# Scaling of the rejected-expert mask in the top-1 expert phase

A Trainium2 kernel in raw Bass, reviewed for correctness before it was run.

## The reference

~~~python
import numpy as np
import jax
import jax.numpy as jnp
def _softmax(x, axis=-1):
    return jax.nn.softmax(x, axis=axis)
def _gelu(x):
    return jax.nn.gelu(x, approximate=True)
def _silu(x):
    return jax.nn.silu(x)
def _sigmoid(x):
    return jax.nn.sigmoid(x)
def _layernorm(x, axis=-1, eps=1e-05):
    m = jnp.mean(x, axis=axis, keepdims=True)
    v = jnp.var(x, axis=axis, keepdims=True)
    return (x - m) / jnp.sqrt(v + eps)
def _scatter_add(tgt, idx, src, axis=0):
    return tgt.at[idx].add(src)
def _segment_sum(src, seg, n):
    return jax.ops.segment_sum(src, seg, n)
kernel_name = 'mk_macaron_d2_jaxref_r8_de8af8'
def setup_inputs(seed: int=0):
    np.random.seed(seed)
    _w = jnp.asarray
    def _L0_attn_setup():
        import jax, jax.numpy as jnp
        import numpy as np
        B, TT, C, H, T = (4, 512, 128, 16, 128)
        K = C // H
        HEAD_DIV = 8.0
        EPS = 1e-05
        LAYER_ID, N_LAYER = (12, 24)
        key = jax.random.key(seed)
        ks = jax.random.split(key, 8)
        r01 = LAYER_ID / (N_LAYER - 1)
        r1a0 = 1.0 - LAYER_ID / N_LAYER
        ddd = (jnp.arange(C, dtype=jnp.float32) / C).reshape(1, 1, C)
        h = jnp.arange(H, dtype=jnp.float32)
        scale = 0.02
        return {'xq': jax.random.normal(ks[0], (B, TT, C), jnp.float32), 'time_mix_k': ddd ** r1a0, 'time_mix_v': ddd ** r1a0 + 0.3 * r01, 'time_mix_r': ddd ** (0.5 * r1a0), 'time_mix_g': ddd ** (0.5 * r1a0), 'time_decay': -8.0 + 7.0 * (h / (H - 1)) ** (0.7 + 1.3 * r01), 'time_faaaa': r01 * (1.0 - h / (H - 1)), 'W_r': jax.random.normal(ks[1], (C, C), jnp.float32) * scale, 'W_k': jax.random.normal(ks[2], (C, C), jnp.float32) * scale, 'W_v': jax.random.normal(ks[3], (C, C), jnp.float32) * scale, 'W_g': jax.random.normal(ks[4], (C, C), jnp.float32) * scale, 'W_o': jax.random.normal(ks[5], (C, C), jnp.float32) * scale, 'ln_w': jnp.ones((C,), jnp.float32), 'ln_b': jnp.zeros((C,), jnp.float32)}
    _L0_attn_in = _L0_attn_setup()
    def _L0_ffn_setup():
        import jax, jax.numpy as jnp
        import numpy as np
        B, S, H = (2, 128, 128)
        E, F = (8, 512)
        GATE_TEMP = 0.1
        key = jax.random.key(seed)
        ks = jax.random.split(key, 6)
        s_h = 1.0 / np.sqrt(H)
        s_f = 1.0 / np.sqrt(F)
        return {'hidden_states': jax.random.normal(ks[0], (B, S, H), dtype=jnp.float32), 'w_router': jax.random.normal(ks[1], (H, E), dtype=jnp.float32) * s_h, 'w_gating': jax.random.normal(ks[2], (H, E), dtype=jnp.float32) * s_h, 'w_gate': jax.random.normal(ks[3], (E, H, F), dtype=jnp.float32) * s_h, 'w_up': jax.random.normal(ks[4], (E, H, F), dtype=jnp.float32) * s_h, 'w_down': jax.random.normal(ks[5], (E, F, H), dtype=jnp.float32) * s_f}
    _L0_ffn_in = _L0_ffn_setup()
    def _L1_attn_setup():
        import jax, jax.numpy as jnp
        import numpy as np
        D_MODEL = 128
        NUM_HEADS = 16
        D_K = D_MODEL // NUM_HEADS
        B, S = (4, 256)
        key = jax.random.key(seed)
        k1, k2, k3 = jax.random.split(key, 3)
        x = jax.random.normal(k1, (B, S, D_MODEL), dtype=jnp.float32)
        w_qkv = jax.random.normal(k2, (3, NUM_HEADS, D_K, D_MODEL), dtype=jnp.float32) / np.sqrt(D_MODEL)
        w_o = jax.random.normal(k3, (D_MODEL, D_MODEL), dtype=jnp.float32) / np.sqrt(D_MODEL)
        return {'x': x, 'w_qkv': w_qkv, 'w_o': w_o}
    _L1_attn_in = _L1_attn_setup()
    def _L1_ffn_setup():
        import jax, jax.numpy as jnp
        import numpy as np
        B, S, D, E = (2, 256, 128, 8)
        key = jax.random.key(seed)
        ks = jax.random.split(key, 5)
        x = jax.random.normal(ks[0], (B, S, D), dtype=jnp.float32)
        router_w = jax.random.normal(ks[1], (E, D), dtype=jnp.float32) * 0.02
        router_b = jnp.zeros((E,), dtype=jnp.float32)
        expert_w = jax.random.normal(ks[2], (E, D, D), dtype=jnp.float32) * 0.02
        expert_b = jnp.zeros((E, D), dtype=jnp.float32)
        return {'x': x, 'router_w': router_w, 'router_b': router_b, 'expert_w': expert_w, 'expert_b': expert_b}
    _L1_ffn_in = _L1_ffn_setup()
    _d = {'L0_attn_xq': _L0_attn_in['xq'], 'L0_attn_time_mix_k': _L0_attn_in['time_mix_k'], 'L0_attn_time_mix_v': _L0_attn_in['time_mix_v'], 'L0_attn_time_mix_r': _L0_attn_in['time_mix_r'], 'L0_attn_time_mix_g': _L0_attn_in['time_mix_g'], 'L0_attn_time_decay': _L0_attn_in['time_decay'], 'L0_attn_time_faaaa': _L0_attn_in['time_faaaa'], 'L0_attn_W_r': _L0_attn_in['W_r'], 'L0_attn_W_k': _L0_attn_in['W_k'], 'L0_attn_W_v': _L0_attn_in['W_v'], 'L0_attn_W_g': _L0_attn_in['W_g'], 'L0_attn_W_o': _L0_attn_in['W_o'], 'L0_attn_ln_w': _L0_attn_in['ln_w'], 'L0_attn_ln_b': _L0_attn_in['ln_b'], 'L0_ffn_w_router': _L0_ffn_in['w_router'], 'L0_ffn_w_gating': _L0_ffn_in['w_gating'], 'L0_ffn_w_gate': _L0_ffn_in['w_gate'], 'L0_ffn_w_up': _L0_ffn_in['w_up'], 'L0_ffn_w_down': _L0_ffn_in['w_down'], 'L1_attn_w_qkv': _L1_attn_in['w_qkv'], 'L1_attn_w_o': _L1_attn_in['w_o'], 'L1_ffn_router_w': _L1_ffn_in['router_w'], 'L1_ffn_router_b': _L1_ffn_in['router_b'], 'L1_ffn_expert_w': _L1_ffn_in['expert_w'], 'L1_ffn_expert_b': _L1_ffn_in['expert_b']}
    _x0 = _d['L0_attn_xq']
    _d['L0_attn_xq'] = jax.random.normal(jax.random.fold_in(jax.random.key(seed), 1), (8, 512, 128), dtype=_x0.dtype)
    del _x0
    return _d
def reference(L0_attn_xq, L0_attn_time_mix_k, L0_attn_time_mix_v, L0_attn_time_mix_r, L0_attn_time_mix_g, L0_attn_time_decay, L0_attn_time_faaaa, L0_attn_W_r, L0_attn_W_k, L0_attn_W_v, L0_attn_W_g, L0_attn_W_o, L0_attn_ln_w, L0_attn_ln_b, L0_ffn_w_router, L0_ffn_w_gating, L0_ffn_w_gate, L0_ffn_w_up, L0_ffn_w_down, L1_attn_w_qkv, L1_attn_w_o, L1_ffn_router_w, L1_ffn_router_b, L1_ffn_expert_w, L1_ffn_expert_b):
    def _L0_attn_ref(xq, time_mix_k, time_mix_v, time_mix_r, time_mix_g, time_decay, time_faaaa, W_r, W_k, W_v, W_g, W_o, ln_w, ln_b):
        import jax, jax.numpy as jnp
        import numpy as np
        B, TT, C, H, T = (4, 512, 128, 16, 128)
        K = C // H
        HEAD_DIV = 8.0
        EPS = 1e-05
        LAYER_ID, N_LAYER = (12, 24)
        x = xq
        B_, TT_, C_ = x.shape
        N = TT_ // T
        xx = jnp.pad(x, ((0, 0), (1, 0), (0, 0)))[:, :-1]
        xr = x * time_mix_r + xx * (1 - time_mix_r)
        xk = x * time_mix_k + xx * (1 - time_mix_k)
        xv = x * time_mix_v + xx * (1 - time_mix_v)
        xg = x * time_mix_g + xx * (1 - time_mix_g)
        r = (xr @ W_r.T).reshape(B_, TT_, H, K).transpose(0, 2, 1, 3)
        k = (xk @ W_k.T).reshape(B_, TT_, H, K).transpose(0, 2, 1, 3)
        v = (xv @ W_v.T).reshape(B_, TT_, H, K).transpose(0, 2, 1, 3)
        g = jax.nn.silu(xg @ W_g.T)
        decay = jnp.exp(-jnp.exp(time_decay))
        u = time_faaaa
        ws = decay ** T
        i_idx = jnp.arange(T)
        wb = decay[:, None] ** i_idx
        wk = decay[:, None] ** (T - 1 - i_idx)
        diff = i_idx[:, None] - i_idx[None, :]
        pw = decay[:, None, None] ** jnp.maximum(diff - 1, 0)
        w_mat = jnp.where(diff > 0, pw, 0.0) + jnp.eye(T, dtype=x.dtype) * u[:, None, None]
        rc = r.reshape(B_, H, N, T, K).transpose(2, 0, 1, 3, 4)
        kc = k.reshape(B_, H, N, T, K).transpose(2, 0, 1, 3, 4)
        vc = v.reshape(B_, H, N, T, K).transpose(2, 0, 1, 3, 4)
        s0 = jnp.zeros((B_, H, K, K), x.dtype)
        def step(s, chunk):
            rr, kk, vv = chunk
            att = jnp.einsum('bhik,bhjk->bhij', rr, kk) * w_mat
            out = att @ vv + jnp.einsum('bhik,bhkv->bhiv', rr, s) * wb[None, :, :, None]
            s_new = ws[None, :, None, None] * s + jnp.einsum('bhjk,bhjv->bhkv', kk * wk[None, :, :, None], vv)
            return (s_new, out)
        _, xo = jax.lax.scan(step, s0, (rc, kc, vc))
        xo = xo.transpose(1, 0, 3, 2, 4).reshape(B_, TT_, H, K)
        y = xo / HEAD_DIV
        mu = y.mean(-1, keepdims=True)
        var = y.var(-1, keepdims=True)
        y = (y - mu) / jnp.sqrt(var + EPS)
        y = y * ln_w.reshape(H, K) + ln_b.reshape(H, K)
        y = y.reshape(B_, TT_, C_)
        return y * g @ W_o.T
    def _L0_ffn_ref(hidden_states, w_router, w_gating, w_gate, w_up, w_down):
        import jax, jax.numpy as jnp
        import numpy as np
        B, S, H = (2, 128, 128)
        E, F = (8, 512)
        GATE_TEMP = 0.1
        x = hidden_states
        router_probs = jax.nn.softmax(jnp.einsum('bsh,he->bse', x, w_router), axis=-1)
        gate_weights = jax.nn.softmax(jnp.einsum('bsh,he->bse', x, w_gating) / GATE_TEMP, axis=-1)
        g = jnp.einsum('bsh,ehf->ebsf', x, w_gate)
        u = jnp.einsum('bsh,ehf->ebsf', x, w_up)
        h = jax.nn.silu(g) * u
        expert_out = jnp.einsum('ebsf,efh->ebsh', h, w_down)
        cw = router_probs * gate_weights
        cw = cw / (jnp.sum(cw, axis=-1, keepdims=True) + 1e-09)
        out = jnp.einsum('ebsh,bse->bsh', expert_out, cw)
        return out
    def _L1_attn_ref(x, w_qkv, w_o):
        import jax, jax.numpy as jnp
        import numpy as np
        D_MODEL = 128
        NUM_HEADS = 16
        D_K = D_MODEL // NUM_HEADS
        B, S = (4, 256)
        seq_len = x.shape[-2]
        d_k = w_qkv.shape[-2]
        qkv = jnp.einsum('bsm,qhkm->qbhsk', x, w_qkv)
        Q, K, V = (qkv[0], qkv[1], qkv[2])
        scores = jnp.einsum('bhsk,bhtk->bhst', Q, K) / jnp.sqrt(jnp.asarray(d_k, x.dtype))
        causal = jnp.tril(jnp.ones((seq_len, seq_len), dtype=bool))
        scores = jnp.where(causal, scores, -jnp.inf)
        probs = jax.nn.softmax(scores, axis=-1)
        attn = jnp.einsum('bhst,bhtk->bhsk', probs, V)
        b, h, s, k = attn.shape
        attn_cat = jnp.transpose(attn, (0, 2, 1, 3)).reshape(b, s, h * k)
        return jnp.einsum('bsd,md->bsm', attn_cat, w_o)
    def _L1_ffn_ref(x, router_w, router_b, expert_w, expert_b):
        import jax, jax.numpy as jnp
        import numpy as np
        B, S, D, E = (2, 256, 128, 8)
        logits = jnp.einsum('bsd,ed->bse', x, router_w) + router_b
        probs = jax.nn.softmax(logits, axis=-1)
        weights = jnp.max(probs, axis=-1)
        top1 = jnp.argmax(probs, axis=-1)
        y_all = jnp.einsum('bsd,eod->bseo', x, expert_w) + expert_b
        y = jnp.take_along_axis(y_all, top1[:, :, None, None], axis=2)[:, :, 0, :]
        out = y * weights[:, :, None]
        return out
    x = L0_attn_xq
    x = x + 0.5 * _L0_ffn_ref(_layernorm(x, axis=-1), L0_ffn_w_router, L0_ffn_w_gating, L0_ffn_w_gate, L0_ffn_w_up, L0_ffn_w_down)
    x = x + _L0_attn_ref(_layernorm(x, axis=-1), L0_attn_time_mix_k, L0_attn_time_mix_v, L0_attn_time_mix_r, L0_attn_time_mix_g, L0_attn_time_decay, L0_attn_time_faaaa, L0_attn_W_r, L0_attn_W_k, L0_attn_W_v, L0_attn_W_g, L0_attn_W_o, L0_attn_ln_w, L0_attn_ln_b)
    x = x + 0.5 * _L0_ffn_ref(_layernorm(x, axis=-1), L0_ffn_w_router, L0_ffn_w_gating, L0_ffn_w_gate, L0_ffn_w_up, L0_ffn_w_down)
    x = x + 0.5 * _L1_ffn_ref(_layernorm(x, axis=-1), L1_ffn_router_w, L1_ffn_router_b, L1_ffn_expert_w, L1_ffn_expert_b)
    x = x + _L1_attn_ref(_layernorm(x, axis=-1), L1_attn_w_qkv, L1_attn_w_o)
    x = x + 0.5 * _L1_ffn_ref(_layernorm(x, axis=-1), L1_ffn_router_w, L1_ffn_router_b, L1_ffn_expert_w, L1_ffn_expert_b)
    return x
_drawn_inputs = setup_inputs
def setup_inputs(seed=0):
    import zlib
    import numpy as np
    out = dict(_drawn_inputs(seed))
    spreads = {'L0_attn_ln_w': (1.0, 0.6),
     'L0_attn_ln_b': (0.0, 0.8),
     'L1_ffn_router_b': (0.0, 0.291),
     'L1_ffn_expert_b': (0.0, 0.509)}
    factors = {'L0_attn_time_mix_k': 5.936,
     'L0_attn_time_mix_v': 6.916,
     'L0_attn_time_mix_r': 6.074,
     'L0_attn_time_mix_g': 6.757,
     'L0_attn_time_decay': 3.972,
     'L0_attn_time_faaaa': 8.0}
    for name, (base, spread) in spreads.items():
        noise = np.random.default_rng([zlib.crc32(name.encode()), seed]).standard_normal(out[name].shape)
        drawn = base * np.exp(spread * noise) if base else spread * noise
        out[name] = jnp.asarray(drawn.astype(out[name].dtype))
    for name, factor in factors.items():
        out[name] = (out[name] * factor).astype(out[name].dtype)
    return out
~~~

## The kernel before

This version produced NaN or inf:

~~~text
NonfiniteError: scratch has 546 nonfinite elements, 13.330078125%
~~~

Parts that the change does not touch are left out, as marked.

~~~python
from contextlib import ExitStack
import concourse.bass as bass
import numpy as np
from concourse import mybir
F32 = mybir.dt.float32
F16 = mybir.dt.float16
BF16 = mybir.dt.bfloat16
ALU = mybir.AluOpType
ACT = mybir.ActivationFunctionType
AX_X = mybir.AxisListType.X
ds = bass.ds
P = 128
BANK = 512
LN_EPS = 1e-5
GN_EPS = 1e-5
HEAD_DIV = 8.0
GATE_TEMP = 0.1
W_UP = 2.0 ** 6
W_DOWN = 1.0 / W_UP
E_OUT = 2.0 ** 14
E_PUSH = 2.0 ** 16 - 2.0 ** 12
E_GROUP = 32
M_UP = 2.0 ** 12
M_DOWN = 1.0 / M_UP
NEG_BIG = -1e30
EXP_CAP = 1e30
NB, S, C = 8, 512, 128
SUB = S // P
NS = NB * SUB
E, F = 8, 512
H, K = 16, 8
NG, HG = 4, 4
GC = HG * K
HR = P // HG
PARTS = 4
MAX_ROW = PARTS - 1
FC = F // P
CHUNKS = E * FC
AHEAD = 3
HSLOTS = 4
LEAD = 2 * SUB
XPAD = 16
XW = S + XPAD
R_SCALE = float(1.0 / np.sqrt(np.float32(K)))
PHASES = ("F", "R", "F", "E", "M", "E")
def columns(parts):
    at, out = 0, {}
    for name, n in parts:
        out[name] = (at, n)
        at += n
    return out, at
LIN, LIN_N = columns([("mixed", 4 * C), ("wo_r", C), ("experts", E * C), ("router", E), ("q", C), ("k", C), ("v", C), ("wo_m", C)])
COL, COL_N = columns([("mix", 4), ("decay_row", 1), ("ln_w", 1), ("ln_b", 1), ("decay", H), ("bonus", H)])
CON, CON_N = columns([("ident", P), ("logit_scale", LEAD * 2 * E), ("distance", P), ("later", P), ("position", P), ("to_end", 1),
                      ("head_mean", P), ("head_mean16", H), ("same_head", P), ("rev_index", SUB * E), ("row_head", HG), ("max_row", 1),
                      ("v_head", HG * C)])
HALF, HALF_N = columns([("ident", P), ("ones", P), ("k_hi", NG * P), ("k_lo", NG * P),
                        ("q_hi", NG * P), ("q_lo", NG * P), ("pick_expert", E * P)])
HALF_LOADED, EXPERT_ROWS = HALF["k_hi"][0], HALF["pick_expert"][0]
BIG, BIG_N = columns([("ident", P), ("keys_after", P), ("queries_before", P)])
def build(nc, x, ffn_router, ffn_w, lin, col, bias, con, half, big, out):
    with ExitStack() as ctx:
        def sb(name, cols, dt=F32):
            return ctx.enter_context(nc.sbuf_tensor(name, [P, cols], dt))
        def sem(name):
            return ctx.enter_context(nc.semaphore(name))
        psum = ctx.enter_context(nc.psum_tensor("psum", [P, 8 * BANK], F32))
        def bank(i, a=0, b=BANK):
            return psum[:, i * BANK + a:i * BANK + b]
        x_tok = sb("x_tok", NS * C)
        x_hi = sb("x_hi", NB * XW, F16)
        x_lo = sb("x_lo", NB * XW, F16)
        con_sb = sb("con_sb", CON_N)
        half_sb = sb("half_sb", HALF_LOADED, F16)
        big_sb = sb("big_sb", BIG_N, BF16)
        col_sb = sb("col_sb", COL_N)
        neg_half = sb("neg_half", SUB * H)
        e_const = sb("e_const", 2 * E)
        raw = sb("raw", LIN_N + E * C + E)
        bias_raw = raw[:, LIN_N:LIN_N + E * C + E]
        ffn_g = [sb(f"ffn_gate_{h}", E * F, F16) for h in ("hi", "lo")]
        ffn_u = [sb(f"ffn_up_{h}", E * F, F16) for h in ("hi", "lo")]
        ffn_d = [sb(f"ffn_down_{h}", E * F, F16) for h in ("hi", "lo")]
        fr_w = [sb(f"fr_{h}", 2 * E, F16) for h in ("hi", "lo")]
        fr_raw = sb("fr_raw", 2 * E)
        ln_stat = sb("ln_stat", SUB * 6)
        ln_mv = sb("ln_mv", SUB * 2)
        ln_var = sb("ln_var", SUB)
        ln_rstd = sb("ln_rstd", SUB)
        minus = sb("minus", P, F16)[:]
        x_norm = sb("x_norm", S)
        SCRATCH = 25928
        scratch = sb("scratch", SCRATCH + S)
        x_halves = scratch[:, SCRATCH:SCRATCH + S].bitcast(F16)
        place, limit = [0], [SCRATCH]
        def carve(cols, dt=F32):
            n = cols if dt == F32 else (cols + 1) // 2
            t = scratch[:, place[0]:place[0] + n]
            place[0] += n
            assert place[0] <= limit[0], (place[0], limit[0])
            return t if dt == F32 else t.bitcast(dt)
        def carve_from(a, b=SCRATCH):
            place[0], limit[0] = a, b
        lg = carve(SUB * 2 * E)
        lg_max = carve(SUB * 2)
        lg_shift = carve(SUB * 2 * E)
        lg_exp = carve(SUB * 2 * E)
        sm_sum = carve(SUB * 2)
        cw_num = carve(SUB * E)
        cw_sum = carve(SUB)
        cw_eps = carve(SUB)
        cw_den = carve(SUB)
        cw_rec = carve(SUB)
        cw_new = carve(SUB * E)
        cw = carve(SUB * E)
        gate_act = [carve(S) for _ in range(2)]
        h32 = [carve(S) for _ in range(HSLOTS)]
        h_hi = [carve(S, F16) for _ in range(HSLOTS)]
        h_lo = [carve(S, F16) for _ in range(HSLOTS)]
        ffn_end = place[0]
        mix_scale = carve(8)
        mix_w = [[carve(4 * C, F16) for _ in range(2)] for _ in range(2)]
        r_wo = [carve(C, F16) for _ in range(2)]
        decay_neg = carve(H)
        decay_row = carve(1)
        w_intra = carve(H * P)
        w_query = carve(P)
        w_chunk = carve(1)
        w_key = carve(H)
        rwkv_set_end = place[0]
        mixed = [carve(4 * C) for _ in range(2)]
        carve_from(rwkv_set_end)
        att = [carve(H * P) for _ in range(2)]
        assert place[0] >= rwkv_set_end + 8 * C
        st_new = carve(C)
        g_var = carve(SUB * H)
        g_rstd = carve(SUB * H)
        r_parts = carve(PARTS * S, F16)
        kr_parts = carve(PARTS * S, F16)
        r_stack = carve(2 * NG * S, F16)
        kr_stack = carve(2 * NG * S, F16)
        r_decay = carve(2 * S)
        k_w = [carve(C) for _ in range(SUB - 1)]
        v_by_head = [carve(HG * (C + K)) for _ in range(SUB)]
        state = [None] + [carve(C) for _ in range(SUB - 1)]
        y_n = raw[:, 0:S]
        y_c = carve(2 * S)
        y_sq = carve(S)
        silu_g = carve(S)
        y_parts = [carve(S, F16) for _ in range(2)]
        carve_from(ffn_end)
        e_w = [carve(E * C + E, F16) for _ in range(2)]
        bias_w = carve(E * C + E, F16)
        m_w = [carve(4 * C, F16) for _ in range(2)]
        set_end = place[0]
        e_max = carve(SUB)
        e_shift = carve(SUB * E)
        e_exp = carve(SUB * E)
        e_sum = carve(SUB)
        e_rec = carve(SUB)
        e_rank = carve(SUB * E)
        e_first = carve(SUB)
        e_not = raw[:, 0:S // 2].bitcast(F16)
        e_bias = raw[:, S // 2:S // 2 + BANK // 2].bitcast(F16)
        e_prob = [carve(SUB) for _ in range(2)]
        e_out = [carve(S, F16) for _ in range(2)]
        e_pick = carve(S)
        e_z = [carve(S) for _ in range(2)]
        e_rows = e_z[0].bitcast(F16)
        q_parts = carve(4 * S, F16)
        k_parts = carve(4 * S, F16)
        q_stack = [[t[:, g * S:(g + 1) * S] for g in range(NG)] for t in (carve(NG * S, F16), ffn_u[0][:, 0:NG * S])]
        k_stack = [[t[:, g * S:(g + 1) * S] for g in range(NG)] for t in (carve(NG * S, F16), ffn_u[0][:, NG * S:2 * NG * S])]
        neg_max = [carve(HG * SUB) for _ in range(2)]
        neg_below = carve(HG * SUB)
        max_row = carve(P, F16)
        y_raw = carve(S)
        den_rec = carve(SUB * HG)
        y_tok = [carve(S) for _ in range(2)]
        yo = [carve(S, F16) for _ in range(2)]
        TILE_W = [S, S - P, S - P]
        probs = [[ffn_g[q][:].bitcast(F32)] + [carve(HG * w) for w in TILE_W[1:]] for q in range(2)]
        v_aug = [w[:].bitcast(F32) for w in ffn_d]
        VAR = 3 * C
        def gn_set(b):
            if isinstance(b, int) and b == NB - 1:
                return (*(att[0][:, i * S:(i + 1) * S] for i in range(4)), st_new[:, 0:SUB * H], st_new[:, SUB * H:2 * SUB * H], 4, (4, 0))
            return y_n, seq(y_c, b % 2), y_sq, silu_g, g_var, g_rstd, 2, (Y, VAR)
        def con_(name):
            a, n = CON[name]
            return con_sb[:, a:a + n]
        def half_(name):
            a, n = HALF[name]
            return half_sb[:, a:a + n]
        def col_(name):
            a, n = COL[name]
            return col_sb[:, a:a + n]
        def raw_(name):
            a, n = LIN[name]
            return raw[:, a:a + n]
        def prob(g, j, r):
            w = S - j * P
            if j < 2:
                return probs[g % 2][j][:, r * w:(r + 1) * w]
            at = r * TILE_W[2] + (j - 2) * 2 * P
            return probs[g % 2][2][:, at:at + w]
        KV, Y, PROJ, ATT = 0, 1, 3, 4
        def own_columns(n):
            return by(v_by_head[n], HG)[:, :, 0:C].rearrange("p r (g c) -> p r g c", g=NG)[:, :, :, 0:K]
        def stack_tile(t, odd, g, rows=slice(0, P), a=0, n=S):
            at = (odd * NG + g) * S + a
            return t[rows, at:at + n]
        ident = con_("ident")
        ident16 = half_("ident")
        def sub(t, s, n=1):
            return t[:, ds(s * P, n * P)]
        def intra(h):
            at = (h % HG * NG + h // HG) * P
            return w_intra[:, at:at + P]
        def seq(t, b):
# ... lines 221 to 247 left out
        ROUTE_STEPS = 8
# ... lines 249 to 259 left out
        E_STEPS = 2
# ... lines 261 to 285 left out
        VECTOR_LOWS = 6
        MORE_LOWS = sum(k % 4 != 2 for k in range(VECTOR_LOWS))
# ... lines 288 to 341 left out
        PIECES = [[(0, 0)], [(1, 0)], [(2, 0), (3, 2 * P)]]
        TILES = [(i, r, pieces) for i, pieces in enumerate(PIECES) for r in range(HG)]
        KT = len(TILES)
        UNITS = NB * NG
        QT = 6
        OPENED = 4
# ... lines 348 to 351 left out
        SCORED, USED = KT * NG, 2 * SUB
# ... lines 353 to 483 left out
        def _(pool):
# ... lines 485 to 501 left out
            def ffn(ph, start, rest):
# ... lines 503 to 522 left out
                def body(b, last):
                    c = c0 + b * CHUNKS
                    for k in range(CHUNKS):
# ... lines 526 to 543 left out
                        if k == 16 and f and next_weights(ph, b):
                            pool.memset(e_not, 1.0 / E_OUT).then_inc(s_erows, 1)
                            pool.memset(e_bias, 0.0).then_inc(s_erows, 1)
                body(0, False)
# ... lines 548 to 684 left out
        def _(act):
# ... lines 686 to 808 left out
            def moe(ph, start, rest):
# ... lines 810 to 817 left out
                def others(b, odd, at=6):
                    act.wait_ge(s_eoutp, b + 1)
                    if not isinstance(b, int) or b > 1:
                        act.wait_ge(s_ey, SUB * b - SUB)
                    act.activation(e_out[odd], bank(at), ACT.Copy, scale=E_OUT).then_inc(s_eout, 1)
                def weigh(t, b, k, odd):
                    act.wait_ge(s_epick, t + 3)
# ... lines 825 to 2471 left out
def shape_constants():
# ... lines 2473 to 2479 left out
    con["rev_index"][:] = np.tile(E - np.arange(E), SUB)
    con["logit_scale"][:] = np.tile(np.repeat([W_DOWN, W_DOWN / GATE_TEMP], E), LEAD)
# ... lines 2482 to 2519 left out
def kernel(**inputs):
# ... lines 2521 to 2524 left out
    for name, a in lay_out({n: np.asarray(a) for n, a in inputs.items()}).items():
        arrays[f"in_{name}_dram"] = np.ascontiguousarray(a)
        args.append(nc.dram_tensor(f"in_{name}_dram", a.shape, mybir.dt.from_np(a.dtype), kind="ExternalInput").ap())
    args.append(nc.dram_tensor("out_dram", (P, NS * C), F32, kind="ExternalOutput").ap())
# ... lines 2529 to 2532 left out
~~~

## The change

The top-1 expert phase builds a token-major mask `e_not`, brings it expert-major into a PSUM bank, and lets ScalarE write it to the fp16 tiles `e_out` with the factor `E_OUT`. The rejected experts are then pushed far away from the chosen one, while entries preset to `1.0 / E_OUT` come out as exact ones. The change lowers `E_OUT` from 2^14 to 2^12 so that the scaled mask stays inside the fp16 range. The preset and the ScalarE scale both follow from the one constant.

~~~diff
--- before.py
+++ after.py
@@ -16,9 +16,9 @@
 HEAD_DIV = 8.0
 GATE_TEMP = 0.1
 W_UP = 2.0 ** 6
 W_DOWN = 1.0 / W_UP
-E_OUT = 2.0 ** 14
+E_OUT = 2.0 ** 12
 E_PUSH = 2.0 ** 16 - 2.0 ** 12
 E_GROUP = 32
 M_UP = 2.0 ** 12
 M_DOWN = 1.0 / M_UP
~~~

## The check

The check is the build for the chip, then a run in the instruction-level simulator with its race detector on. The run must end, and the outputs must be finite and agree with the reference within bounds. The ways it can end:

A. it passes
B. a data race: two accesses to the same memory (SBUF, PSUM or DRAM) that nothing orders, a PSUM bank conflict among them
C. a semaphore race: a wait that different increments can meet, or an increment or clear that is not ordered with a wait and can change what the wait sees
D. deadlock or hang: instructions wait on each other for ever, whether the build finds the cycle, the simulator stops, or the run times out
E. NaN or inf turns up in an output or on the way
F. wrong values: finite, but they differ from the reference by more than the check allows
G. a read of memory that was never written or still holds another tile's data, or an access out of bounds
H. the build refuses the kernel: no space, an operand or instruction that the hardware rules do not allow, or a check of the builder such as low-precision accumulation
I. the chip stops the program with an error

## The review, before the run

Only the value of a constant changes. No instruction, address, shape or semaphore count moves. The visible uses are `pool.memset(e_not, 1.0 / E_OUT)` and `act.activation(e_out[odd], bank(at), ACT.Copy, scale=E_OUT)`. The code that fills `e_not` and consumes `e_out` is left out, so its form is inferred below.

**Range of `e_out`, the main risk.** The tile is fp16, whose largest finite value is 65504. At 2^14 any PSUM value of 4 or more becomes inf. The reported failure is 546 elements, and 546 / 0.13330078125 = 4096. That size fits a read of `E_GROUP` = 32 rows by 128 tokens.

Also, 546 = 7 × 78, which is seven rejected experts for each of 78 tokens. `rev_index` is `E - np.arange(E)`, so it runs from 8 to 1. `e_rank` and `e_first` suggest a mask of "first minus rank": 0 for the chosen expert, and 8 − top1 for the others when no logits tie.

A value of 4 or more then means top1 ≤ 4. That is five experts of eight, or about 80 of 128 tokens, and 78 is a close match. On this reading the mask never exceeds 8. The new maximum is 8 × 4096 = 32768, finite and exact in fp16. A factor of 2^13 would give 65536 and still overflow, so 2^12 is the largest power of two that works.

A competing reading is a scaled logit gap with no bound of 8. The new limit is just under 16 instead of 4, so that reading leaves some chance of a remaining inf. The names and the factor of seven speak against it.

**The ones.** `e_not` is fp16, and 2^-12 is a normal, exact fp16 number (2^-14 was the smallest normal one). If these entries pass through an identity product into fp32 PSUM, the Copy multiplies them by 2^12 and yields exactly 1.0. ScalarE computes in fp32, as the Trainium skill's "ScalarE: Activation LUTs" states, so the only rounding is the fp16 write. Any bias rows multiplied by these ones keep their scale.

**Strength of the push.** The smallest nonzero mask entry is now 4096 instead of 16384. If the row constants carry `E_PUSH` = 61440, which fp16 holds exactly, the smallest push is about 2.5e8 and the largest about 2.0e9. Both are finite in fp32.

Expert outputs are around 0.56 in standard deviation: weights give 0.02·√128 ≈ 0.23 and bias about 0.51. Even with a scale of 2^12 they stay near 10^4, so a max over experts still picks the chosen one. The chosen column receives an exact zero and loses no bits.

This place deserves the least trust. If some path uses `E_OUT` alone as the push against outputs scaled by 2^12, then 4096 would be too small and the wrong expert could win. A left-out literal that still assumes 2^14 would likewise give wrong values.

**Ordering.** `others` still waits `act.wait_ge(s_eoutp, b + 1)` before it reads the bank. From b = 2 on it waits `act.wait_ge(s_ey, SUB * b - SUB)`. Before rewriting a tile for trip b, the consumers of trips 0 to b−2 account for SUB·(b−1) increments, so the wait matches two alternating tiles. The two `e_not`/`e_bias` memsets still make two increments of `s_erows`.

**Space and layout.** `carve` sizes do not depend on the constant. `e_not` and `e_bias` occupy adjacent halves of `raw[:, 0:S]` and do not overlap. No uninitialised read is added.

**What the old run did not reach.** The old run stopped in an expert phase, so later work may not have been exercised in this state. That includes phase M, the final expert phase and the last stores. Nothing visible points to a fault there, but it keeps some chance of a later race or mismatch.

Chances: A 0.76, B 0.04, C 0.02, D 0.02, E 0.05, F 0.08, G 0.01, H 0.01, I 0.01.

Forecast: A

## The result

The version passed the check. It also gave the right result on a Trainium2 chip.

## Why

The kernel holds because 2^12 is small enough for fp16 and every visible use of the factor follows the constant. The earlier run reported 546 nonfinite elements in `scratch`. After a one-constant edit, the whole check passes and a Trainium2 chip gives the right result. The two versions differ only in `E_OUT`, so the old 2^14 was the cause.

**Range.** `e_out` is carved as `carve(S, F16)`, and ScalarE fills it with `act.activation(e_out[odd], bank(at), ACT.Copy, scale=E_OUT)`. The largest finite fp16 value is 65504. At 2^14 a bank value of 4 gives 65536, which becomes inf, while 3 gives 49152. At 2^12 the same 4 gives 16384.

The lines that build the mask are left out. `con["rev_index"][:] = np.tile(E - np.arange(E), SUB)` holds 8 down to 1. With `e_rank` and `e_first`, it suggests a mask of 0 for the chosen expert and at most 8 for the rest. On that reading the new maximum is 8 × 4096 = 32768. A factor of 2^13 would give 65536 and overflow again when expert 0 is chosen (not run).

**The ones.** `pool.memset(e_not, 1.0 / E_OUT)` writes the reciprocal of the scale that ScalarE later applies. `e_not` is an fp16 view, and 2^-12 is exact there. If those entries pass unchanged through the bank, the product is exactly 1. The old value left as a literal in one of the two places would have broken the pair. With 2^-14 left in the memset, for example, the entries would become 0.25 and scale whatever rows they select (not run).

**The push.** A smaller factor also weakens the push on rejected experts. The smallest nonzero entry falls from 16384 to 4096. `E_PUSH` is 2^16 − 2^12 = 61440. If the two are multiplied, the smallest push is about 2.5e8 and the largest about 2.0e9, both finite in fp32. The matching output shows that the weaker push still lets the chosen expert win on these inputs. How the push is formed is not visible.

**Ordering.** Nothing in the ordering moved. `act.wait_ge(s_eoutp, b + 1)` stands before ScalarE's read of the bank. `act.wait_ge(s_ey, SUB * b - SUB)` applies from b = 2, where it asks for 4. If consumers add `SUB` per trip, that is all of trip 0, the previous user of the tile if `odd` is the trip's parity. Asking for one increment fewer, this wait alone would no longer cover the last counted consumer (not run). The race detector accepted the ordering as it stands.

**Later phases.** `PHASES` ends in "E", "M", "E". The passing run went through all of them, so no second fault that the check can see was waiting behind the overflow.

**Not settled.** The exact mask values, the tile of `scratch` in which the old run's nonfinite values were found, and the margin on other inputs are not shown. The count fits the reading: 546 = 7 × 78 and 546 / 0.13330078125 = 4096. That is support, not proof.

## On a chip

The right result on a Trainium2 chip closes most of what the simulator pass leaves open, for the inputs of that run. The PSUM page of the Trainium skill says accumulation bits persist from the kernel that ran before, so a matmul group that starts without clearing them could depend on that history. The matmul flags are left out, so nothing shown says whether this applies here.

## The review in hindsight

The forecast was right. The deciding step was the bound drawn from `rev_index`: "On this reading the mask never exceeds 8. The new maximum is 8 × 4096 = 32768, finite and exact in fp16." The review also named the competing reading of an unbounded logit gap and gave it a chance instead of dropping it. It checked the opposite risk too, that a smaller factor might push too weakly.

One step was looser than it looked: "That size fits a read of `E_GROUP` = 32 rows by 128 tokens." The size 4096 is also `E` × `S` = 8 × 512. On that shape 78 tokens of 512 would not match the five eighths, a share that itself assumes every expert is chosen equally often, which the drawn `L1_ffn_router_b` makes unlikely. The match with "about 80 of 128 tokens" therefore leans on a shape chosen because it fits. The bound of 8 rests on `rev_index` and the tile names and does not need that match.

## What to carry to other kernels

When a scale is lowered to cure an overflow in a narrow dtype, work out the largest value that enters the write and multiply it by the new factor. Then check the other end: that the smallest nonzero value still does its job. Find every reciprocal or preset paired with the scale and confirm that it comes from the same constant. A count of nonfinite elements in the failing run can be set against the range of inputs that would overflow.
